# A change to a kernel

A Trainium2 kernel in raw Bass. Each change is traced through the code before it is run; then its result is given, and at the end why.

## The inputs

From the reference program:

~~~python
kernel_name = 'mk_xattn_seq_d1_seqx_r4_95ed9b'
~~~

The reference program's inputs, by name, type and shape:

~~~text
x: float32 [4, 512, 512]
ctx_2048: float32 [4, 512, 512]
mask_BxS2_bf1: bool [4, 512]
L0_xattn_ln1_w: float32 [512]
L0_xattn_ln1_b: float32 [512]
L0_xattn_q_w: float32 [512, 512]
L0_xattn_q_b: float32 [512]
L0_xattn_k_w: float32 [512, 512]
L0_xattn_k_b: float32 [512]
L0_xattn_v_w: float32 [512, 512]
L0_xattn_v_b: float32 [512]
L0_xattn_cproj_w: float32 [512, 512]
L0_xattn_cproj_b: float32 [512]
L0_xattn_ln2_w: float32 [512]
L0_xattn_ln2_b: float32 [512]
L0_xattn_fc_w: float32 [512, 2048]
L0_xattn_fc_b: float32 [2048]
L0_xattn_proj_w: float32 [2048, 512]
L0_xattn_proj_b: float32 [512]
~~~

## The kernel

This version passes the check below. Parts that the changes do not touch are left out, as marked.

~~~python
import concourse.bass as bass
from concourse import mybir
from contextlib import ExitStack
def cross_attention_block(nc: bass.Bass, x, ctxT, mask, vecs, q_w, k_w, v_w, c_w, c_b, fc_w, pj_w, pj_b, out):
    F32 = mybir.dt.float32
    R = mybir.dt.float32r
    U8 = mybir.dt.uint8
    ALU = mybir.AluOpType
    ACT = mybir.ActivationFunctionType
    AX = mybir.AxisListType
    B = 4
    SCALE = 1.0 / float(32 ** 0.5)
    EPS = 1e-5
    NS = 16
# ... lines 15 to 18 left out
    with ctx:
        def sb(name, shape, dt):
            return ctx.enter_context(nc.sbuf_tensor(name, shape, dt))
        with nc.sbuf_tensor("SUMS", [128, 4, 512], F32) as SUMS:
            pass
        BIG = sb("BIG", [128, 24576], R)
        with nc.sbuf_tensor("WK", [128, 8192], R) as WK:
            pass
        with nc.sbuf_tensor("Pt", [128, 6, 2, 512], F32) as Pt, nc.sbuf_tensor("HN", [128, 4, 512], F32) as HN:
            pass
        SLX = sb("SLX", [128, 8192], R)
        with nc.sbuf_tensor("RAWY", [128, 2, 4, 512], F32) as RAWY:
            pass
        YT0 = sb("YT0", [128, 2, 4, 512], R)
        with nc.sbuf_tensor("V", [128, 2, 4, 512], F32) as V:
            with nc.sbuf_tensor("CF", [128, 2, 4, 512], F32) as CF:
                pass
            with nc.sbuf_tensor("CV", [128, 2, 4, 512], R) as CV:
# ... lines 37 to 41 left out
        R1 = sb("R1", [128, 4, 512], F32)
# ... lines 43 to 48 left out
        vec = cols[:, 0:28].rearrange("p (v k) -> p v k", k=4)
# ... lines 50 to 67 left out
        AT = [part(BIG, 16384 + s * 2048, 4) for s in range(2)]
        YT = [YT0, YT1]
        LN = [HN, R0, R0, R0]
# ... lines 71 to 82 left out
        def bank(i):
            return ps[i // 2][:, i % 2, :]
        qs = nc.dram_tensor("qs", (NS, 2, 4, 32, 512), F32, kind="Internal").ap()
        ks = nc.dram_tensor("ks", (NS, 2, 4, 32, 512), F32, kind="Internal").ap()
        hd = nc.dram_tensor("hd", (16, 128, 512), F32, kind="Internal").ap()
        mk = nc.dram_tensor("mk", (B, 512), F32, kind="Internal").ap()
        on = nc.dram_tensor("on", (1, 512), F32, kind="Internal").ap()
# ... lines 90 to 94 left out
        raw = [RAWY[:, 0], RAWY[:, 1], R0[:, :, :], R1[:, :, :]]
        RAW_X = [(3, 0), (2, 1), (0, 2), (2, 2)]
        RAW_C = [(1, 0), (1, 1), (3, 1), (1, 2)]
# ... lines 98 to 107 stand in the diff
            for i in range(n):
                S[f"{name}{i}"] = ctx.enter_context(nc.semaphore(f"s_{name}{i}"))
        for i, parts in enumerate((4, 4, 2, 2)):
# ... lines 111 to 116 left out
            def wait_ge(self, name, n):
                if self.met.get(name, 0) < n:
                    self.eng.wait_ge(S[name], n)
                    self.met[name] = n
# ... lines 121 to 124 left out
        def evicted(b, n):
            return ("a_v", 4 * b + n + 1) if n < 4 else ("v_ql", 8 * b + n - 3)
        PARTS = {}
        def two_in_three_steps(i, u, v):
            PARTS[i] = ([(u, 0)], [(u, 1)], [(u, 2)])
            PARTS[i + 1] = ([(u, 3)], [], [(v, 0), (v, 1)])
# ... lines 131 to 138 stand in the diff
                if b < 2:
                    two_in_three_steps(16 * b + 26 + 3 * (c // 2), ("v", b + 2, c), ("v", b + 2, c + 1))
        ENDS = {i: u for i in PARTS for part in PARTS[i] for u, k in part if k == 3}
        UNITS = [ENDS[i] for i in range(NI) if i in ENDS]
        YT_STEPS = (50, 52, 54, 56)
        def ready(u):
            return "p_un", UNITS.index(u) + 1
        def left(u):
            kind, b, c = u
            return ("a_v" if kind == "v" else "v_cp", 4 * b + c + 1)
        EARLY = 6
        GROUPS = {i: EARLY + i for i in range(NI) if EARLY + i < 4 * NS}
        TURNS = {4 * q + 4 - EARLY: q for q in range(1, NS)}
        def plan_psum():
# ... lines 153 to 156 left out
            def ring_a(key):
                put(key, 4 + len(a) % 2, ("a_ra", len(a) + 1))
# ... lines 159 to 162 left out
            def group(n):
                for j in range(4):
                    ring_b(("s1", 4 * n + j))
# ... lines 166 to 174 left out
            place["pv"] = (6, last[6])
            for i in range(NI):
                s, kc = divmod(i, 4)
# ... lines 178 to 183 left out
                if i in YT_STEPS:
                    ring_b(("yt", YT_STEPS.index(i)))
                if i in GROUPS:
                    group(GROUPS[i])
                if kc == 1 and s:
                    ring_b(("sm", s - 1))
            put(("sm", NS - 1), 7, None)
# ... lines 191 to 193 left out
        def added(s, pair, hp):
            m = 2 * s + pair
            if hp and m >= 27:
                return "v_ac", m - 26
            return "g_ac", 2 * m + hp + 1 if m < 27 else m + 28
# ... lines 199 to 210 stand in the diff
            sp = Lane(eng)
            def load_raw(i, src, parts):
                m = 4 // parts
                for h in range(parts):
                    eng.dma_start(raw[i][:, m * h:m * h + m, :], src[:, m * h:m * h + m, :]).then_inc(S[f"d_raw{i}{h}"], 16)
            def store_qk(b, g, which):
# ... lines 217 to 219 left out
                for h, done in ((0, "a_qh"), (1, "v_ql")):
# ... lines 221 to 223 left out
            def load_stack(s):
                n = s % 3
                sem = S[f"d_st{n}"]
                qd, kd = STK[n][0].bitcast(F32), STK[n][1].bitcast(F32)
                if s < 3:
                    sp.wait_ge(*made(*((2, 7), (2, 11), (3, 7))[s]))
                    sp.wait_ge("d_on", 16)
                    for row in (qd[96:97], kd[97:98]):
                        eng.dma_start(row, on.rearrange("(o a) t -> o a t", a=1).broadcast_to([1, 4, 512])).then_inc(sem, 16)
                else:
                    sp.wait_ge("p_ra", last_s2(s - 3))
                sp.wait_ge(f"d_qk{s % 4}", 32 * (2 * (s // 4) + 2))
                sp.wait_ge("d_mk", 16)
                for r, h in ((0, 0), (32, 1), (64, 0)):
                    eng.dma_start(qd[r:r + 32], qs[s, h].rearrange("j d t -> d j t")).then_inc(sem, 16)
                for r, h in ((0, 0), (32, 0), (64, 1)):
                    eng.dma_start(kd[r:r + 32], ks[s, h].rearrange("j d t -> d j t")).then_inc(sem, 16)
                eng.dma_start(kd[96:97], mk[s // 4:s // 4 + 1].rearrange(
                    "o (a t) -> o a t", a=1).broadcast_to([1, 4, 512])).then_inc(sem, 16)
            def load_lead(s):
                n = s % 2
                if s < 2:
                    sp.wait_ge("p_tr", 12)
                elif s < 14:
                    sp.wait_ge("p_rb", RB[("s1", 16 * (s - 2) + 15)] + 1)
                else:
                    sp.wait_ge(*ready(("v", 3, 3)))
                sp.wait_ge(f"d_qk{s % 4}", 32 * (2 * (s // 4) + 2))
                for h, scr in ((0, qs), (1, ks)):
                    eng.dma_start(lead(s)[:, h, :].bitcast(F32), scr[s, 0].rearrange("j d t -> (j d) t")).then_inc(S[f"d_hi{n}"], 16)
            def load_mask(b):
                if b >= 2:
                    sp.wait_ge("v_rb", RB[("s1", 64 * (b - 1) - 1)] + 1)
                sp.wait_ge("d_mk", 16)
                eng.dma_start(FU[:, b % 2, :], mk[b].partition_broadcast(128)).then_inc(S[f"d_mb{b}"], 16)
            def store_max(q):
                sp.wait_ge("a_ra", RA[("mt", q)] + 1)
                eng.dma_start(STK[q % 3][0].bitcast(F32)[97:98, :, :], mT[:, :].bitcast(F32)).then_inc(S["d_m"], 16)
            def load_context(b):
                if b > 1:
                    sp.wait_ge(*ready(("v", b - 1, 3)))
                for k in range(4):
                    eng.dma_start(CF[:, 1, k, :], cv[b][:, k, :]).then_inc(S[f"d_cv{k}"], 16)
            def load_slab(f):
                n = f % 2
                if f < 2:
                    sp.wait_ge("p_pv", 48)
                else:
                    sp.wait_ge(*lows(f - 2))
                eng.dma_start(RW[:, n, 0:512].rearrange("p (k n) -> p k n", k=4),
                              kp(fc_w)[:, :, f * 128:(f + 1) * 128]).then_inc(S[f"d_w{n}"], 16)
                eng.dma_start(RW[:, n, 512:1024], pj_w[f * 128:(f + 1) * 128, :]).then_inc(S[f"d_w{n}"], 16)
            def ln2_load(b):
# ... lines 277 to 282 left out
                for c in range(4):
                    sp.wait_ge(f"d_hd{c}", 16 * (b + 1))
                    eng.dma_start(LN[b][:, c, :], hd[4 * b + c]).then_inc(S[f"d_h{c}"], 16)
# ... lines 286 to 298 left out
            eng.dma_start(on.rearrange("a (p c) -> (a p) c", c=32), ones[0:16, :]).then_inc(S["d_on"], 16)
            eng.dma_start(cbt[:, :], c_b.partition_broadcast(128)).then_inc(S["d_cb"], 16)
            sp.wait_ge("v_lo", 9)
# ... lines 302 to 315 stand in the diff
                    load_raw(3, cv[2], 2)
                if b == 1:
                    sp.wait_ge("g_lo", 5)
                    load_raw(1, cv[3], 2)
# ... lines 320 to 334 stand in the diff
                s, kc = divmod(i, 4)
                b = i // 16
                if kc == 0 and s >= 1 and s + 2 < NS:
                    load_stack(s + 2)
                if i in TURNS:
                    store_max(TURNS[i])
                if i % 16 == 0 and b < 3:
                    load_context(b + 1)
                if i in (1, 12, 28):
                    load_mask(1 + (1, 12, 28).index(i))
                if kc == 3 and s + 3 < NS:
                    load_lead(s + 3)
                if i - 1 in ENDS and ENDS[i - 1][0] == "c":
# ... lines 348 to 350 left out
                if i % 16 == 11:
                    for c in range(4):
                        if b == 0:
                            sp.wait_ge("v_wc", c + 1)
# ... lines 355 to 359 left out
                if i == 48:
                    load_slab(0)
                    load_slab(1)
                if i in SLABS:
# ... lines 364 to 378 stand in the diff
                    load_slab(i + 6)
                if i == 9:
                    load_slab(15)
# ... lines 382 to 394 left out
        def _(eng):
# ... lines 396 to 400 left out
            def psum(key):
# ... lines 402 to 404 left out
                return bank(bk)
            def first_V():
                for h in range(4):
                    pe.wait_ge("v_hi", h + 1)
                    pe.wait_ge("a_hi", h + 1)
# ... lines 410 to 415 left out
            def product(u, k):
# ... lines 417 to 419 left out
                if kind == "v":
                    pe.wait_ge("g_cv", 4 * b + k - 3)
                    ins = mm3(outp, [CV[:, h, k, cols_c] for h in range(2)], [w[:, k, :] for w in WV], k == 0, k == 3)
                else:
                    pe.wait_ge("v_wc", k + 1)
                    pe.wait_ge("a_ah", 4 * b + k + 1)
                    pe.wait_ge("g_al", 4 * b + k + 1)
# ... lines 427 to 429 left out
            def proj_T(b, g, which):
# ... lines 431 to 433 left out
                for h in range(2):
                    if which:
                        pe.wait_ge("v_hi", 5)
                        if h:
                            pe.wait_ge("a_hi", 7)
                        pe.wait_ge("g_lo", 2 + h)
                        pe.wait_ge("a_xh", 4 * b + 2 + 2 * h)
                        pe.wait_ge("g_xl", 4 * b + 2 + 2 * h)
                    else:
                        pe.wait_ge("a_hi", 5 + h)
                        if h:
                            pe.wait_ge("v_lo", 9)
                        else:
                            pe.wait_ge("g_lo", 1)
                        if b:
                            pe.wait_ge("a_hi", 6 + 2 * b + h)
                            pe.wait_ge("g_lo", 2 + 2 * b + h)
# ... lines 451 to 455 left out
            def x_turn(b):
                pe.wait_ge("cst", 2)
                pe.wait_ge("v_nm", 4 * (b + 1))
                for k in range(4):
                    if b:
                        pe.wait_ge("v_fu", 4 * (b - 1) + k + 1)
                    for c in range(4):
                        ins = eng.transpose(bank(k)[:, c * 128:(c + 1) * 128],
                                            raw[RAW_X[b][0]][:, c, k * 128:(k + 1) * 128], ident[:, :])
                    ins.then_inc(S["p_tr"], 1)
            def s1(group):
                s, qc = divmod(group, 4)
                pe.wait_ge(f"d_hi{s % 2}", 32 * (s // 2 + 1))
                psum(("s1", 4 * group + 3))
                for j in range(4):
                    r = slice(32 * j, 32 * j + 32)
                    eng.matmul(psum(("s1", 4 * group + j)), lead(s)[r, 0, qc * 128:(qc + 1) * 128], lead(s)[r, 1, :],
                               start=True, stop=True).then_inc(S["p_rb"], 1)
            def turn_maxima(q):
                pe.wait_ge("cst", 2)
                pe.wait_ge("v_rb", RB[("s1", 16 * q + 15)] + 1)
                bk = psum(("mt", q))
                eng.transpose(bk[0:16, 0:128], mx[:, q % 2, :], ident[:, :]).then_inc(S["p_ra"], 1)
            def s2(i, j):
                s, kc = divmod(i, 4)
# ... lines 481 to 486 left out
            def pv(i):
                s, kc = divmod(i, 4)
                b, g = divmod(s, 4)
                pe.wait_ge("a_ra", RA[("s2", i, 3)] + 1)
                pe.wait_ge("a_v", 4 * (b + 1))
                if kc == 0:
                    if s:
                        pe.wait_ge("a_pv", s)
                    else:
                        pe.wait_ge(*PSUM["pv"][1])
                for j in range(4):
                    r = (2 * i + j // 2) % 6
                    c = (4 * g + j) * 32
                    ins = eng.matmul(bank(6)[32 * j:32 * j + 32, :], V[:, b % 2, kc, c:c + 32], Pt[:, r, j % 2, :],
                                     start=kc == 0, stop=kc == 3)
                ins.then_inc(S["p_pv"], 1)
            def sums(s):
# ... lines 504 to 512 left out
                ins.then_inc(S["p_rb" if s < NS - 1 else "p_sm"], 1)
            def cproj(b, c, outp):
                pe.wait_ge("v_wc", 4)
                pe.wait_ge("a_ah", 4 * b + 4)
                pe.wait_ge("g_al", 4 * b + 4)
                for k in range(4):
                    ins = mm3(outp, [a[:, k, c * 128:(c + 1) * 128] for a in AT], [w[:, k, :] for w in WC], k == 0, k == 3)
                return ins
# ... lines 521 to 524 left out
            def fc(i):
# ... lines 526 to 529 left out
                pe.wait_ge("a_xh", 20 + 4 * b)
                pe.wait_ge("g_xl", 20 + 4 * b)
                if i < 2:
                    pe.wait_ge("a_ra", NA)
                else:
                    pe.wait_ge("a_g", i - 1)
                for k in range(4):
                    ins = mm3(bank(4 + i % 2), [sl[h][:, k * 128:(k + 1) * 128] for h in range(2)],
                              [Y[:, h, k, :] for h in range(2)], k == 0, k == 3)
                ins.then_inc(S["p_fc"], 1)
            def pj(i):
                b, f = divmod(i, NF)
                sl = slab(f)
                pe.wait_ge("v_hl", i + 1)
                for c in range(4):
                    if f == 0:
                        if b:
                            pe.wait_ge("v_o", 4 * (b - 1) + c + 1)
                        else:
                            pe.wait_ge("a_ra", NA)
                            pe.wait_ge("v_rb", NB)
                    mm3(bank(c), [HR[:, i % 2, h, c * 128:(c + 1) * 128] for h in range(2)], [sl[2], sl[3]],
                        f == 0, f == NF - 1).then_inc(S["p_pr"], 1)
            first_V()
            for b in range(B):
                for g in range(4):
# ... lines 556 to 573 stand in the diff
                s2(i, 0)
                s2(i, 1)
                for u, k in first:
# ... lines 577 to 579 left out
                if i in YT_STEPS:
                    k = YT_STEPS.index(i)
                    pe.wait_ge("v_nm", 20)
                    y_turn(0, k, psum(("yt", k))).then_inc(S["p_rb"], 1)
                if i in GROUPS and i not in PARTS:
                    s1(GROUPS[i])
                s2(i, 2)
                s2(i, 3)
                for u, k in second:
# ... lines 589 to 598 stand in the diff
            for i in range(NJ + 1):
                b, f = divmod(i, NF)
                if i < NJ:
                    fc(i)
                if i == 0:
# ... lines 604 to 616 stand in the diff
                    if b == 0 and k < 2:
                        pe.wait_ge("v_cp", 12 + 4 - k)
                    else:
                        pe.wait_ge("v_fu", 16 + 4 * b + k - 1)
                    y_turn(b + 1, k, bank(6 + f % 2)).then_inc(S["p_ym"], 1)
        @block.scalar
        def _(eng):
            act = Lane(eng)
            def split_ctx(b):
# ... lines 626 to 628 left out
                for h in range(2):
                    act.wait_ge(f"d_raw{i}{h}", 16 * (n + 1))
                    eng.activation(CT[b % 2][0][:, 2 * h:2 * h + 2, :], raw[i][:, 2 * h:2 * h + 2, :],
                                   ACT.Copy).then_inc(S["a_hi"], 1)
            def x_high(b):
                for k in range(4):
                    act.wait_ge("v_fu", 4 * b + k + 1)
                    eng.activation(XT[b % 2][0][:, k, :], R2[:, k, :], ACT.Copy).then_inc(S["a_xh"], 1)
            def qk_high(b, g, which):
# ... lines 638 to 640 left out
                act.wait_ge("d_vec", 16)
# ... lines 642 to 644 left out
                eng.activation(QK[n][:, 0, :], bank(PSUM[u][0]), ACT.Identity,
                               bias=vec[:, 3 - which, g:g + 1]).then_inc(S["a_qh"], 1)
            def copy_maxima(q):
# ... lines 648 to 651 left out
                eng.activation(mT[:, :], bank(PSUM[("mt", q)][0])[0:16, 0:128], ACT.Copy, scale=-1.0).then_inc(S["a_ra"], 1)
            def exp(i, j):
# ... lines 654 to 658 left out
                else:
                    act.wait_ge("p_pv", i - 2)
                    act.wait_ge(*added((i - 3) // 4, (i - 3) % 4 // 2, j // 2))
# ... lines 662 to 678 stand in the diff
            def copy_v(u):
                kind, b, c = u
                act.wait_ge(*ready(u))
                if b >= 2:
                    act.wait_ge("p_pv", 16 * (b - 1))
                eng.activation(V[:, b % 2, c, :], bank(PSUM[u][0]), ACT.Copy).then_inc(S["a_v"], 1)
            def context_high(b, k):
                act.wait_ge(f"d_cv{k}", 16 * b)
                eng.activation(CV[:, 0, k, :], CF[:, 1, k, :], ACT.Copy).then_inc(S["a_cv"], 1)
            def gelu(i):
                b, f = divmod(i, NF)
                n = i % 2
                g = HN[:, n, :] if i < 12 else R1[:, n, :]
                act.wait_ge("p_fc", i + 1)
# ... lines 693 to 699 stand in the diff
            eng.dma_start(cols[:, :], vecs).then_inc(S["d_vec"], 16)
            for h in range(4):
                act.wait_ge(f"d_raw1{h}", 16)
                eng.activation(CT[0][0][:, h:h + 1, :], raw[1][:, h:h + 1, :], ACT.Copy).then_inc(S["a_hi"], 1)
            for h in range(2):
                act.wait_ge(f"d_raw2{h}", 16)
                eng.activation(WKQ[0][:, 2 * h:2 * h + 2, :], raw[2][:, 2 * h:2 * h + 2, :], ACT.Copy).then_inc(S["a_hi"], 1)
            act.wait_ge("d_raw01", 32)
            eng.activation(WKQ[2][:, 2:4, :], raw[0][:, 2:4, :], ACT.Copy).then_inc(S["a_hi"], 1)
            for b in range(B):
                for c in range(4 if b == 0 else 0):
                    act.wait_ge(*made(0, c))
                    eng.activation(V[:, 0, c, :], bank(PSUM[(0, c)][0]), ACT.Copy).then_inc(S["a_v"], 1)
                for g in range(4):
                    if b == 0 and g == 2:
                        x_high(0)
                    qk_high(b, g, 0)
                if b < 3:
                    split_ctx(b + 1)
                    if b:
                        x_high(b + 1)
                for g in range(4):
# ... lines 722 to 729 stand in the diff
                exp(i, 0)
                exp(i, 1)
                if i in TURNS:
                    copy_maxima(TURNS[i])
                if kc == 1 and s:
# ... lines 735 to 737 left out
                if i in ENDS and ENDS[i][0] == "v":
                    copy_v(ENDS[i])
                if i >= 5 and kc == 3 and (s - 1) % 4:
                    split_out(s - 1)
                if i >= 5 and kc == 2 and (s - 2) % 4 == 0:
                    split_out(s - 2)
                if b < 3 and i % 16 in (3, 4, 6, 7):
                    context_high(b + 1, (3, 4, 6, 7).index(i % 16))
                if i in YT_STEPS:
                    k = YT_STEPS.index(i)
                    act.wait_ge("v_rb", RB[("yt", k)] + 1)
                    eng.activation(YT0[:, 0, k, :], turned(k), ACT.Copy).then_inc(S["a_xh"], 1)
                if 1 <= i <= 4:
                    act.wait_ge("d_wc", 16)
                    for n in range(4):
                        act.wait_ge(f"d_qk{n}", 256)
                    eng.activation(WC[0][:, i - 1, :], R2[:, i - 1, :], ACT.Copy).then_inc(S["a_wc"], 1)
            copy_pv(NS - 1)
            for i in range(NJ):
                b, f = divmod(i, NF)
                gelu(i)
                if i == 0:
                    split_out(NS - 1)
                if b + 1 < B and 11 <= f < 15:
# ... lines 762 to 767 left out
                    eng.activation(YT[(b + 1) % 2][:, 0, k, :], FU[:, k % 2, :], ACT.Copy).then_inc(S["a_xh"], 1)
        @block.vector
        def _(eng):
            dve = Lane(eng)
            def statistics(src, slot, n, c):
                eng.bn_stats(st[:, c, :], src[:, c, :]).then_inc(S["v_bn"], 1)
            def variances(slot, n):
# ... lines 775 to 778 left out
                eng.tensor_scalar(ve[:, slot, :], mv[:, slot, :, 1], EPS, None, ALU.add).then_inc(S["v_ve"], 1)
            def norm(src, slot, n, c):
                dve.wait_ge("g_rs", n + 1)
                eng.tensor_scalar(src[:, c, :], src[:, c, :], mv[:, slot, c, 0:1], rs[:, slot, c:c + 1],
                                  ALU.subtract, ALU.mult).then_inc(S["v_nm"], 1)
# ... lines 784 to 791 left out
            def x_affine(b):
                dve.wait_ge("d_vec", 16)
                if b == 0:
                    dve.wait_ge("d_mk", 16)
                if b >= 2:
                    dve.wait_ge(*made(b - 2, 11))
                for k in range(4):
                    dve.wait_ge("p_tr", 4 * b + k + 1)
                    if b:
                        dve.wait_ge("g_xl", 4 * (b - 1) + k + 1)
                    eng.tensor_scalar(R2[:, k, :], bank(k), vec[:, 0, k:k + 1], vec[:, 1, k:k + 1],
                                      ALU.mult, ALU.add).then_inc(S["v_fu"], 1)
            def qk_low(b, g, which):
                kq = 8 * b + 4 * which + g
                u = (b, 4 + 4 * which + g)
                dve.wait_ge("d_vec", 16)
                dve.wait_ge("a_qh", kq + 1)
                eng.scalar_tensor_tensor(
                    out=QK[kq % 4][:, 1, :], in0=bank(PSUM[u][0]), scalar=vec[:, 3 - which, g:g + 1],
                    in1=QK[kq % 4][:, 0, :].bitcast(F32), op0=ALU.add, op1=ALU.subtract).then_inc(S["v_ql"], 1)
            def maximum(tile):
                s, n = divmod(tile, 16)
                qc, j = divmod(n, 4)
                dve.wait_ge("p_rb", RB[("s1", tile)] + 1)
                if s >= 2:
                    dve.wait_ge("p_ra", RA[("mt", s - 2)] + 1)
                dve.wait_ge(f"d_mb{s // 4}", 16)
                scores = bank(PSUM[("s1", tile)][0])
                eng.tensor_tensor_reduce(out=scores, in0=scores, in1=FU[:, s // 4 % 2, :], scale=1.0, scalar=-3.4e38, op0=ALU.add,
                                         op1=ALU.max, accum_out=mx[:, s % 2, 4 * j + qc:4 * j + qc + 1]).then_inc(S["v_rb"], 1)
            def residual(u):
                kind, b, c = u
                dve.wait_ge(*ready(u))
                dve.wait_ge("g_xc", 4 * b + c + 1)
                eng.tensor_tensor(R2[:, c, :], bank(PSUM[u][0]), R2[:, c, :], ALU.add).then_inc(S["v_cp"], 1)
            def divide_a(s):
                dve.wait_ge(*summed(s))
                eng.transpose(R1[:, 1, :], bank(PSUM[("sm", s)][0])).then_inc(S["v_rb" if s < NS - 1 else "v_t1"], 1)
            def divide_b(s):
# ... lines 831 to 844 stand in the diff
                dve.wait_ge(f"d_w{n}", 32 * (f // 2 + 1))
                if f < 1:
                    dve.wait_ge(*ready(("v", 3, 3)))
                elif f < 3:
                    dve.wait_ge("p_ra", last_s2(13))
                elif f < 5:
                    dve.wait_ge("p_ra", last_s2(14))
                elif f < 6:
                    dve.wait_ge("p_ra", NA)
                else:
                    dve.wait_ge("p_pv", NI)
                    dve.wait_ge(*added(NS - 1, 1, 0))
                    dve.wait_ge(*added(NS - 1, 1, 1))
                if f == 8:
                    dve.wait_ge("p_sm", 1)
                if 11 <= f < 15:
                    dve.wait_ge("p_cp", 4)
                if f == 15:
# ... lines 863 to 869 stand in the diff
            for h in range(4):
                dve.wait_ge(f"d_raw0{h}", 16)
                eng.tensor_copy(WV[0][:, h:h + 1, :], raw[0][:, h:h + 1, :]).then_inc(S["v_hi"], 1)
                dve.wait_ge("v_hi", h + 1)
                eng.tensor_tensor(WV[1][:, h:h + 1, :], raw[0][:, h:h + 1, :], WV[0][:, h:h + 1, :].bitcast(F32),
                                  ALU.subtract).then_inc(S["v_lo"], 1)
                dve.wait_ge(f"d_raw1{h}", 16)
                dve.wait_ge("a_hi", h + 1)
                eng.tensor_tensor(CT[0][1][:, h:h + 1, :], raw[1][:, h:h + 1, :], CT[0][0][:, h:h + 1, :].bitcast(F32),
                                  ALU.subtract).then_inc(S["v_lo"], 1)
            dve.wait_ge("d_raw21", 16)
            dve.wait_ge("a_hi", 6)
            eng.tensor_tensor(WKQ[1][:, 2:4, :], raw[2][:, 2:4, :], WKQ[0][:, 2:4, :].bitcast(F32),
                              ALU.subtract).then_inc(S["v_lo"], 1)
# ... lines 884 to 886 left out
            eng.tensor_scalar(mf, R2[0:4, 0, 0:128].bitcast(U8), 1.0, None, ALU.subtract).then_inc(S["v_mf"], 1)
            dve.wait_ge("v_mf", 1)
            eng.tensor_scalar(mf, mf, 2.0 ** 127, None, ALU.mult).then_inc(S["v_mf"], 1)
            dve.wait_ge("d_raw00", 32)
            eng.tensor_copy(WKQ[2][:, 0:2, :], raw[0][:, 0:2, :]).then_inc(S["v_hi"], 1)
            for b in range(B):
                if 0 < b < 3:
                    x_norm(b + 1)
                for g in range(4):
                    if b == 0 and g == 2:
# ... lines 897 to 921 stand in the diff
                    if k >= 2:
                        dve.wait_ge("g_xl", 16 + k - 1)
                    eng.tensor_scalar(turned(k), bank(PSUM[("yt", k)][0]), vec[:, 5, k:k + 1], vec[:, 6, k:k + 1],
                                      ALU.mult, ALU.add).then_inc(S["v_rb"], 1)
                if i in ENDS and ENDS[i][0] == "c":
                    residual(ENDS[i])
                if i in GROUPS:
                    for j in range(4):
                        maximum(4 * GROUPS[i] + j)
                if i >= 54 and kc % 2:
                    r = (2 * i + 1) % 6
                    dve.wait_ge("a_ra", RA[("s2", i, 3)] + 1)
                    dve.wait_ge(*summed(s - 1))
                    eng.tensor_tensor(pair_sums(s)[kc // 2][:, 2:4, :], Pt[:, (r - 2) % 6, :, :], Pt[:, r, :, :],
                                      ALU.add).then_inc(S["v_ac"], 1)
                if 1 <= i <= 4:
# ... lines 938 to 953 stand in the diff
                if i < NJ:
                    n = i % 2
                    g = HN[:, n, :] if i < 12 else R1[:, n, :]
                    dve.wait_ge("a_g", i + 1)
# ... lines 958 to 961 left out
                    eng.tensor_copy(HR[:, n, 0, :], g).then_inc(S["v_hh"], 1)
                    dve.wait_ge("v_hh", i + 1)
                    eng.tensor_tensor(HR[:, n, 1, :], g, HR[:, n, 0, :].bitcast(F32), ALU.subtract).then_inc(S["v_hl"], 1)
# ... lines 965 to 978 stand in the diff
                if 1 <= i < 10:
                    split_slab(i + 5)
                if i == 13:
                    split_slab(15)
                if i < NJ and b + 1 < B:
                    if 3 <= f < 7:
                        dve.wait_ge(f"d_h{f - 3}", 16 * (b + 2))
                        statistics(R0, (b + 1) % 2, 5 + b, f - 3)
                    if f == 6:
                        variances((b + 1) % 2, 5 + b)
                    if 7 <= f < 11:
                        norm(R0, (b + 1) % 2, 5 + b, f - 7)
                    if 11 <= f < 15:
                        k = f - 11
                        dve.wait_ge("p_ym", 4 * b + k + 1)
                        dve.wait_ge("g_xl", 16 + 4 * b + k + 3)
                        eng.tensor_scalar(FU[:, k % 2, :], bank(6 + f % 2), vec[:, 5, k:k + 1], vec[:, 6, k:k + 1],
                                          ALU.mult, ALU.add).then_inc(S["v_fu"], 1)
        @block.gpsimd
        def _(eng):
            pool = Lane(eng)
            def low(dst, src, high, name):
                eng.tensor_tensor(dst, src, high.bitcast(F32), ALU.subtract).then_inc(S[name], 1)
            def root(slot, n):
                pool.wait_ge("cst", 4)
                pool.wait_ge("v_ve", n + 1)
                eng.tensor_tensor(rs[:, slot, :], ve[:, slot, :], mh[:, :], ALU.pow).then_inc(S["g_rs"], 1)
            def x_low(b):
                for k in range(4):
                    pool.wait_ge("a_xh", 4 * b + k + 1)
                    low(XT[b % 2][1][:, k, :], R2[:, k, :], XT[b % 2][0][:, k, :], "g_xl")
            def ctx_low(b):
                i = RAW_C[b][0]
                for h in range(2):
                    pool.wait_ge("a_hi", 6 + 2 * b + h)
                    low(CT[b % 2][1][:, 2 * h:2 * h + 2, :], raw[i][:, 2 * h:2 * h + 2, :],
                        CT[b % 2][0][:, 2 * h:2 * h + 2, :], "g_lo")
            def context_low(b, k):
# ... lines 1017 to 1024 stand in the diff
                    pool.wait_ge(*summed(11))
                low(YT[b % 2][:, 1, k, :], FU[:, k % 2, :] if b else turned(k), YT[b % 2][:, 0, k, :], "g_xl")
            def slab_low(f):
                sl = slab(f)
                for h in range(2):
                    pool.wait_ge("v_sh", 2 * f + h + 1)
                    low(sl[2 * h + 1], RW[:, f % 2, 512 * h:512 * h + 512], sl[2 * h], "g_sl")
# ... lines 1032 to 1037 left out
            pool.wait_ge("a_hi", 5)
            low(WKQ[1][:, 0:2, :], raw[2][:, 0:2, :], WKQ[0][:, 0:2, :], "g_lo")
            root(0, 0)
            pool.wait_ge("v_hi", 5)
            low(WKQ[3][:, 0:2, :], raw[0][:, 0:2, :], WKQ[2][:, 0:2, :], "g_lo")
            pool.wait_ge("a_hi", 7)
            low(WKQ[3][:, 2:4, :], raw[0][:, 2:4, :], WKQ[2][:, 2:4, :], "g_lo")
# ... lines 1045 to 1049 left out
                root(b % 2, b)
                ctx_low(b)
                x_low(b)
# ... lines 1053 to 1058 stand in the diff
                        pool.wait_ge("a_ra", RA[("s2", i, 2 * hp + 1)] + 1)
                        if s == 0:
                            pool.wait_ge("p_tr", 16)
# ... lines 1062 to 1065 left out
                        eng.tensor_tensor(pair_sums(s)[kc // 2][:, 2 * hp:2 * hp + 2, :], Pt[:, (r - 2) % 6, :, :], Pt[:, r, :, :],
                                          ALU.add).then_inc(S["g_ac"], 1)
                if i >= 5 and kc == 3 and (s - 1) % 4:
                    out_low(s - 1)
                if i >= 5 and kc == 2 and (s - 2) % 4 == 0:
                    out_low(s - 2)
                if b < 3 and i % 16 in (4, 6, 8):
                    for k in {4: (0, 1), 6: (2,), 8: (3,)}[i % 16]:
                        context_low(b + 1, k)
                if i in YT_STEPS:
                    y_low(0, YT_STEPS.index(i))
                if 12 <= i % 16:
                    c = i % 16 - 12
# ... lines 1079 to 1093 stand in the diff
                    slab_low(15)
                if f == (8 if b == 0 else 3):
                    for c in range(4):
                        pool.wait_ge("d_pb", 16)
                        pool.wait_ge(f"d_hb{c}", 16 * (b + 1))
                        eng.tensor_tensor(R2[:, c, :], R2[:, c, :], cbt[:, :], ALU.add).then_inc(S["g_hb"], 1)
# ... lines 1100 to 1128 left out
~~~

## The check

Each version is built for the chip and then run in the instruction-level simulator with its race detector on. The run must end, and the outputs must be finite and agree with the reference within bounds. A version can fail by a data race, a semaphore race, a deadlock, NaN or inf, wrong values, a read of memory that it has not written, or a refusal by the build. The simulator fills memory that was never written with NaN and refuses most reads of bytes that still belong to an earlier tile.

## Change 1, to the kernel above

~~~diff
--- before.py
+++ after.py
@@ -98,10 +98,10 @@
         S = {}
         for name in ("cst",
                      "p_pj", "p_un", "p_tr", "p_ra", "p_rb", "p_pv", "p_sm", "p_cp", "p_ym", "p_fc", "p_pr",
-                     "a_hi", "a_cv", "a_v", "a_qh", "a_xh", "a_ra", "a_pv", "a_ab", "a_ah", "a_wc", "a_g",
+                     "a_hi", "a_cv", "a_v", "a_qh", "a_xh", "a_ra", "a_pv", "a_ah", "a_wc", "a_g",
                      "v_hi", "v_lo", "v_bn", "v_ag", "v_ve", "v_nm", "v_mf", "v_fu", "v_ql", "v_rb", "v_t1", "v_rc",
-                     "v_t2", "v_at", "v_wc", "v_ac", "v_sh", "v_sl", "v_hh", "v_hl", "v_o", "v_cp",
-                     "g_rs", "g_lo", "g_cv", "g_xl", "g_ac", "g_al", "g_xc", "g_sl", "g_hb",
+                     "v_t2", "v_wc", "v_ac", "v_sh", "v_sl", "v_hh", "v_hl", "v_o", "v_cp",
+                     "g_rs", "g_lo", "g_cv", "g_xl", "g_ac", "g_at", "g_al", "g_xc", "g_sl", "g_hb",
                      "d_vec", "d_m8", "d_mk", "d_on", "d_cb", "d_pb", "d_wc", "d_m"):
             S[name] = ctx.enter_context(nc.semaphore("s_" + name))
         for name, n in (("d_st", 3), ("d_qk", 4), ("d_xr", 4), ("d_hd", 4), ("d_h", 4), ("d_hb", 4), ("d_o", 4), ("d_cv", 4), ("d_w", 2), ("d_hi", 2), ("d_mb", 4)):
@@ -131,8 +131,9 @@
             PARTS[i + 2] = ([(v, 2)], [(v, 3)], [])
         for c in range(4):
             u = ("v", 1, c)
-            PARTS[8 + 2 * c] = ([(u, 0)], [(u, 1)], [])
-            PARTS[9 + 2 * c] = ([(u, 2)], [(u, 3)], [])
+            PARTS[4 + 3 * c] = ([(u, 0)], [(u, 1)], [])
+            PARTS[5 + 3 * c] = ([(u, 2)], [], [])
+            PARTS[6 + 3 * c] = ([(u, 3)], [], [])
         for b in range(3):
             for c in (0, 2):
                 two_in_three_steps(16 * b + 20 + 3 * (c // 2), ("c", b, c), ("c", b, c + 1))
@@ -199,12 +200,12 @@
         def summed(s):
             return ("p_rb", RB[("sm", s)] + 1) if s < NS - 1 else ("p_sm", 1)
         def lows(f):
-            return ("v_sl", 2 * f - 2) if 2 <= f < 5 else ("g_sl", 2 * f + 2 if f < 2 else 2 * f - 4)
+            return ("v_sl", 2 * f - 2) if f in (2, 3) else ("g_sl", 2 * f + 2 if f < 2 else 2 * f - 2)
         def stacked(s):
             return 32 + 112 * (s // 3 + 1)
         def last_s2(s):
             return RA[("s2", 4 * s + 3, 3)] + 1
-        SLABS = (50, 56, 57, 60)
+        SLABS = (50, 56, 57, 60, 61)
         block = ctx.enter_context(nc.Block())
         @block.sync
         def _(eng):
@@ -302,14 +303,9 @@
             sp.wait_ge("g_lo", 1)
             load_raw(2, xv[1], 2)
             for b in range(B):
-                if b == 3:
-                    load_stack(1)
                 for g in range(4):
                     store_qk(b, g, 0)
                 if b == 2:
-                    load_mask(0)
-                    load_lead(0)
-                    load_lead(1)
                     load_stack(0)
                 if b == 0:
                     sp.wait_ge("p_tr", 4)
@@ -320,15 +316,19 @@
                     sp.wait_ge("p_tr", 8)
                     load_raw(2, xv[3], 2)
                 if b == 3:
-                    load_stack(2)
+                    store_max(0)
+                    load_stack(1)
                 for g in range(4):
-                    if b == 3 and g == 2:
-                        store_max(0)
                     store_qk(b, g, 1)
                     if b == 0 and g == 1:
                         sp.wait_ge("g_lo", 3)
                         load_raw(0, xv[2], 2)
+                if b == 1:
+                    load_mask(0)
+                    load_lead(0)
+                    load_lead(1)
             load_lead(2)
+            load_stack(2)
             sp.wait_ge("g_xl", 16)
             eng.dma_start(R2[:, :, :], kp(c_w)).then_inc(S["d_wc"], 16)
             for i in range(NI):
@@ -364,15 +364,14 @@
                     load_slab(SLABS.index(i) + 2)
             sp.wait_ge("g_xc", 16)
             eng.dma_start(cbt[:, :], pj_b.partition_broadcast(128)).then_inc(S["d_pb"], 16)
-            load_slab(6)
             for i in range(NJ + 1):
                 b, f = divmod(i, NF)
                 if i >= 1 and f == 0:
                     for c in range(4):
                         sp.wait_ge("v_o", 4 * (b - 1) + c + 1)
                         eng.dma_start(ov[4 * (b - 1) + c], R2[:, c, :]).then_inc(S[f"d_o{c}"], 16)
-                if 2 <= i < 6:
-                    c = i - 2
+                if 4 <= i < 8:
+                    c = i - 4
                     sp.wait_ge("v_cp", 12 + c + 1)
                     eng.dma_start(hd[12 + c], R2[:, c, :]).then_inc(S[f"d_hd{c}"], 16)
                 if 1 <= i < 9:
@@ -556,18 +555,20 @@
                     if b == 0 and g == 2:
                         x_turn(0)
                     proj_T(b, g, 0)
-                    if b == 3:
-                        s1(g)
+                    if b == 3 and g < 3:
+                        s1(2 + g)
                 if 0 < b < 3:
                     x_turn(b + 1)
                 for g in range(4):
-                    if b == 3 and g == 1:
+                    if b == 3 and g == 0:
                         turn_maxima(0)
                     proj_T(b, g, 1)
-                    if b == 0 and g == 1:
-                        x_turn(1)
-                    if b == 3 and g < 2:
-                        s1(4 + g)
+                    if b == 2 and g >= 2:
+                        s1(g - 2)
+                    if b == 3 and g == 0:
+                        s1(5)
+                if b == 0:
+                    x_turn(1)
             for i in range(NI):
                 s, kc = divmod(i, 4)
                 first, second, third = PARTS.get(i, ((), (), ()))
@@ -589,10 +590,10 @@
                     product(u, k)
                 if i in GROUPS and i in PARTS:
                     s1(GROUPS[i])
+                if i:
+                    pv(i - 1)
                 if kc == 1 and s:
                     sums(s - 1)
-                if i:
-                    pv(i - 1)
                 for u, k in third:
                     product(u, k)
             pv(NI - 1)
@@ -604,13 +605,13 @@
                     sums(NS - 1)
                 if i >= 1:
                     pj(i - 1)
-                if 2 <= i < 6:
-                    if i < 4:
+                if 3 <= i < 7:
+                    if i < 5:
                         pe.wait_ge("a_pv", NS)
                         pe.wait_ge("v_t1", 1)
                     else:
-                        pe.wait_ge("v_cp", 12 + i - 3)
-                    cproj(3, i - 2, bank(6 + i % 2)).then_inc(S["p_cp"], 1)
+                        pe.wait_ge("v_cp", 12 + i - 4)
+                    cproj(3, i - 3, bank(6 + i % 2)).then_inc(S["p_cp"], 1)
                 if i < NJ and b + 1 < B and 11 <= f < 15:
                     k = f - 11
                     pe.wait_ge("v_nm", 16 + 4 * (b + 1) + 4)
@@ -662,17 +663,14 @@
                 eng.activation(Pt[:, r, j % 2, :], bank(PSUM[("s2", i, j)][0]), ACT.Exp, scale=SCALE).then_inc(S["a_ra"], 1)
             def split_out(s):
                 b, g = divmod(s, 4)
-                ta = R1[:, 3, :]
-                act.wait_ge("v_at", s + 1)
-                eng.activation(ta, ta, ACT.Identity, bias=vec[:, 4, g:g + 1]).then_inc(S["a_ab"], 1)
-                act.wait_ge("a_ab", s + 1)
+                act.wait_ge("g_at", s + 1)
                 if g == 0:
                     act.wait_ge(*(ready(("c", b - 1, 3)) if b else made(3, 11)))
-                eng.activation(AT[0][:, g, :], ta, ACT.Copy).then_inc(S["a_ah"], 1)
+                eng.activation(AT[0][:, g, :], R1[:, 3, :], ACT.Identity, bias=vec[:, 4, g:g + 1]).then_inc(S["a_ah"], 1)
             def copy_pv(s):
                 act.wait_ge("p_pv", 4 * s + 4)
                 if s:
-                    act.wait_ge("v_at", s)
+                    act.wait_ge("g_at", s)
                 else:
                     act.wait_ge("g_lo", 7)
                 eng.activation(R1[:, 0, :], bank(6), ACT.Copy).then_inc(S["a_pv"], 1)
@@ -693,7 +691,7 @@
                 if i < 2:
                     act.wait_ge("p_rb", RB[("yt", 3)] + 1)
                 elif i in (12, 13):
-                    act.wait_ge("v_at", NS)
+                    act.wait_ge("g_at", NS)
                 else:
                     act.wait_ge("v_hl", i - 1)
                 eng.activation(g, bank(4 + i % 2), ACT.Gelu_apprx_tanh, bias=fcb[:, f:f + 1]).then_inc(S["a_g"], 1)
@@ -722,8 +720,8 @@
                     if b == 3 and g == 2:
                         copy_maxima(0)
                     qk_high(b, g, 1)
-                    if b == 0 and g == 1:
-                        x_high(1)
+                if b == 0:
+                    x_high(1)
             for i in range(NI):
                 s, kc = divmod(i, 4)
                 b = i // 16
@@ -831,14 +829,10 @@
                 dve.wait_ge(*(("v_rb", RB[("sm", s)] + 1) if s < NS - 1 else ("v_t1", 1)))
                 eng.reciprocal(rc[:, :], R1[:, 1, 0:512:32]).then_inc(S["v_rc"], 1)
                 dve.wait_ge("v_rc", s + 1)
+                if s:
+                    dve.wait_ge("g_at", s)
                 eng.transpose(R1[:, 2, :].rearrange("p (a b) -> p a b", b=32),
                               rc[:, :].rearrange("p (a o) -> p a o", o=1).broadcast_to([128, 16, 32])).then_inc(S["v_t2"], 1)
-            def divide_c(s):
-                dve.wait_ge("v_t2", s + 1)
-                dve.wait_ge("a_pv", s + 1)
-                if s:
-                    dve.wait_ge("g_al", s)
-                eng.tensor_tensor(R1[:, 3, :], R1[:, 0, :], R1[:, 2, :], ALU.mult).then_inc(S["v_at"], 1)
             def split_slab(f):
                 sl = slab(f)
                 n = f % 2
@@ -863,7 +857,7 @@
                     dve.wait_ge("v_hl", 12)
                 for h in range(2):
                     eng.tensor_copy(sl[2 * h], RW[:, n, 512 * h:512 * h + 512]).then_inc(S["v_sh"], 1)
-                    if 2 <= f < 5:
+                    if f in (2, 3):
                         dve.wait_ge("v_sh", 2 * f + h + 1)
                         eng.tensor_tensor(sl[2 * h + 1], RW[:, n, 512 * h:512 * h + 512], sl[2 * h].bitcast(F32),
                                           ALU.subtract).then_inc(S["v_sl"], 1)
@@ -897,25 +891,26 @@
                         x_affine(0)
                         x_norm(1)
                     qk_low(b, g, 0)
-                    if b == 3:
+                    if b == 3 and g < 3:
                         for j in range(4):
-                            maximum(4 * g + j)
+                            maximum(8 + 4 * g + j)
                 if 0 < b < 3:
                     x_affine(b + 1)
                 for g in range(4):
                     qk_low(b, g, 1)
-                    if b == 0 and g == 1:
-                        x_affine(1)
-                    if b == 3 and g < 2:
+                    if b == 2 and g >= 2:
                         for j in range(4):
-                            maximum(16 + 4 * g + j)
+                            maximum(4 * (g - 2) + j)
+                    if b == 3 and g == 0:
+                        for j in range(4):
+                            maximum(20 + j)
+                if b == 0:
+                    x_affine(1)
             for i in range(NI):
                 s, kc = divmod(i, 4)
                 if kc == 2 and s:
                     divide_a(s - 1)
                     divide_b(s - 1)
-                if kc == 3 and s:
-                    divide_c(s - 1)
                 if i in YT_STEPS:
                     k = YT_STEPS.index(i)
                     dve.wait_ge("p_rb", RB[("yt", k)] + 1)
@@ -938,16 +933,15 @@
                     dve.wait_ge("a_wc", i)
                     eng.tensor_tensor(WC[1][:, i - 1, :], R2[:, i - 1, :], WC[0][:, i - 1, :].bitcast(F32),
                                       ALU.subtract).then_inc(S["v_wc"], 1)
-                if 30 <= i < 34:
-                    dve.wait_ge(f"d_h{i - 30}", 16)
-                    statistics(HN, 0, 4, i - 30)
-                if i == 34:
+                if 36 <= i < 40:
+                    dve.wait_ge(f"d_h{i - 36}", 16)
+                    statistics(HN, 0, 4, i - 36)
+                if i == 40:
                     variances(0, 4)
-                if i in (36, 38, 40, 42):
-                    norm(HN, 0, 4, (i - 36) // 2)
+                if 43 <= i < 47:
+                    norm(HN, 0, 4, i - 43)
                 if i in SLABS:
                     split_slab(SLABS.index(i))
-            split_slab(4)
             split_slab(5)
             for i in range(NJ + 1):
                 b, f = divmod(i, NF)
@@ -965,14 +959,13 @@
                 if i == 0:
                     divide_a(NS - 1)
                     divide_b(NS - 1)
-                    divide_c(NS - 1)
                 if i >= 1 and f == 0:
                     for c in range(4):
                         dve.wait_ge("p_pr", 4 * (i - 1) + c + 1)
                         dve.wait_ge("g_hb", 4 * (b - 1) + c + 1)
                         eng.tensor_tensor(R2[:, c, :], bank(c), R2[:, c, :], ALU.add).then_inc(S["v_o"], 1)
-                if 2 <= i < 6:
-                    c = i - 2
+                if 3 <= i < 7:
+                    c = i - 3
                     dve.wait_ge("p_cp", c + 1)
                     dve.wait_ge("g_xc", 12 + c + 1)
                     eng.tensor_tensor(R2[:, c, :], bank(6 + i % 2), R2[:, c, :], ALU.add).then_inc(S["v_cp"], 1)
@@ -1017,8 +1010,16 @@
                 pool.wait_ge("a_cv", 4 * b + k - 3)
                 low(CV[:, 1, k, :], CF[:, 1, k, :], CV[:, 0, k, :], "g_cv")
             def out_low(s):
+                pool.wait_ge("d_vec", 16)
                 pool.wait_ge("a_ah", s + 1)
-                low(AT[1][:, s % 4, :], R1[:, 3, :], AT[0][:, s % 4, :], "g_al")
+                eng.scalar_tensor_tensor(out=AT[1][:, s % 4, :], in0=R1[:, 3, :], scalar=vec[:, 4, s % 4:s % 4 + 1],
+                                         in1=AT[0][:, s % 4, :].bitcast(F32), op0=ALU.add, op1=ALU.subtract).then_inc(S["g_al"], 1)
+            def divide_c(s):
+                pool.wait_ge("v_t2", s + 1)
+                pool.wait_ge("a_pv", s + 1)
+                if s:
+                    pool.wait_ge("a_ah", s)
+                eng.tensor_tensor(R1[:, 3, :], R1[:, 0, :], R1[:, 2, :], ALU.mult).then_inc(S["g_at"], 1)
             def y_low(b, k):
                 pool.wait_ge("a_xh", 16 + 4 * b + k + 1)
                 if b == 0:
@@ -1053,6 +1054,8 @@
             for i in range(NI):
                 s, kc = divmod(i, 4)
                 b = i // 16
+                if kc == 3 and s:
+                    divide_c(s - 1)
                 if kc % 2:
                     for hp in range(2 if i < 54 else 1):
                         r = (2 * i + hp) % 6
@@ -1079,15 +1082,16 @@
                     pool.wait_ge("d_cb", 16)
                     pool.wait_ge(f"d_xr{c}", 16 * (b + 1))
                     eng.tensor_tensor(R2[:, c, :], R2[:, c, :], cbt[:, :], ALU.add).then_inc(S["g_xc"], 1)
-                if i == 34:
+                if i == 41:
                     root(0, 4)
-                if i in SLABS[:2]:
+                if i in SLABS and SLABS.index(i) not in (2, 3):
                     slab_low(SLABS.index(i))
-            slab_low(5)
             for i in range(NJ):
                 b, f = divmod(i, NF)
                 if i == 0:
+                    divide_c(NS - 1)
                     out_low(NS - 1)
+                    slab_low(5)
                 if 1 <= i < 10:
                     slab_low(i + 5)
                 if i == 13:
~~~

### Trace

1. The diff, hunk by hunk.
- Semaphores: `a_ab` and `v_at` go, `g_at` comes.
- `PARTS`: the four ("v", 1, c) units move from two trips at 8+2c and 9+2c to three trips at 4+3c, 5+3c and 6+3c.
- `lows`, `SLABS`: `v_sl` now covers slabs 2 and 3; slab 4 joins the loop at i = 61.
- SP prologue: `load_stack`, `load_mask(0)`, `load_lead` and `store_max(0)` move; `load_slab(6)` goes; the hd stores go from 2..5 to 4..7.
- PE prologue: s1 groups 0..5 and `x_turn(1)` move. PE loop: `pv(i - 1)` comes before `sums(s - 1)`. Tail: `cproj` moves one trip later.
- ACT: `split_out` becomes one activation of R1[:, 3] with bias; `copy_pv` and `gelu` wait on `g_at`; `x_high(1)` moves.
- DVE: `divide_c` is removed, `divide_b` gets a `g_at` wait, `maximum` and `x_affine(1)` move, and the LN statistics and norms move.
- Pool: `divide_c` is added, `out_low` becomes a `scalar_tensor_tensor`, and `root(0, 4)` and the `slab_low` calls move.

2. Names. The removed `a_ab` and `v_at` have their printed waits in `split_out`, `copy_pv` and `gelu`, all rewritten. `g_at` is incremented only in `divide_c`, once per s, so it reaches 16 = NS. The waits at NS in `gelu` match that total.

3. Pool `divide_c(s)`. It reads R1[:, 0] after `a_pv` >= s+1 and R1[:, 2] after `v_t2` >= s+1, and writes R1[:, 3]. All three are SBUF, so the rule against PSUM operands on this engine is kept. The removed wait was `g_al` >= s, for the earlier reader `out_low(s-1)`. Is that reader still ahead?
- s = 0: `divide_c(0)` at i = 7, `out_low(0)` at i = 10, `divide_c(1)` at i = 11.
- s = 4: `divide_c(4)` at i = 23, `out_low(4)` at i = 26, `divide_c(5)` at i = 27.
- The reader is now on Pool too, earlier in program order. The Trainium skill's GPSIMD page says each core keeps to its own 16 partitions and starts instruction N+1 after its share of N, so a same-partition overwrite follows the read.
- The ACT reader is covered by `a_ah` >= s.

4. R1[:, 0] and R1[:, 2] as overwritten buffers. `copy_pv(s)` waits `g_at` >= s, and `divide_b(s)` waits `g_at` >= s before its transpose into R1[:, 2]. Both wait for `divide_c(s-1)`, the last reader. Closed.

5. `out_low`. AT[0] becomes R1[:, 3] + bias rounded, and AT[1] becomes (R1[:, 3] + bias) - AT[0]. The same sum is split, with the `vec[:, 4, s % 4]` column on both sides, and `pool.wait_ge("d_vec", 16)` covers the cols load. Values agree.

6. `PARTS`, c = 0. The entries are:
- `PARTS[4]` = ([(u, 0)], [(u, 1)], [])
- `PARTS[5]` = ([(u, 2)], [], [])
- `PARTS[6]` = ([(u, 3)], [], [])

with u = ("v", 1, 0). A "v" product waits `pe.wait_ge("g_cv", 4 * b + k - 3)`; for b = 1 this is 1, 2, 3, 4 for k = 0..3. Are those counts reachable at the new trips?

7. Producers of `g_cv`. ACT runs `context_high(b + 1, (3, 4, 6, 7).index(i % 16))`, so a_cv 1, 2, 3, 4 come at i = 3, 4, 6, 7. Pool runs `{4: (0, 1), 6: (2,), 8: (3,)}[i % 16]`, so g_cv 1 and 2 come at i = 4, g_cv 3 at i = 6 and g_cv 4 at i = 8. The diff changes neither line.

8. Trip i = 4. The first list (k = 0) needs g_cv 1, which needs ACT's trip 3 and Pool's trip 4; Pool's kc is 0, so no sum precedes it. The second list (k = 1) is after `s2(4, 2)` and `s2(4, 3)`, so ACT can finish its four exps of trip 4 and run `context_high(1, 1)`. This trip can pass.

9. Trip i = 5. PE order is `s2(i, 0)`, `s2(i, 1)`, the loop over `first`, then `s2(i, 2)`, `s2(i, 3)`. The first list holds (u, 2), so PE waits for g_cv 3 before `s2(5, 2)` and `s2(5, 3)` are issued.

10. Can Pool reach g_cv 3 without those two? At i = 5, kc = 1, so `if kc % 2` holds. With hp = 1 the wait is `pool.wait_ge("a_ra", RA[("s2", i, 2 * hp + 1)] + 1)`, key ("s2", 5, 3). That count is made by `exp(5, 3)`, which reads the bank written by `s2(5, 3)`. Pool therefore stays in trip 5 and cannot run `context_low(1, 2)` in trip 6.

11. The cycle is: PE's product (u, 2) waits for Pool's `context_low(1, 2)`; Pool waits for ACT's `exp(5, 3)`; ACT waits for PE's `s2(5, 3)`; that matmul stands behind the product on PE. Could another `g_cv` increment open it? The only printed one is in `context_low`, and its only printed call is at residues 4, 6 and 8. The old placement had k = 2 first at i = 9, after Pool's trip 8, which is why it did not block. The body around `product` is partly left out, but its printed wait and its place before `s2(i, 2)` decide this.

12. Trip i = 6 would want g_cv 4 from Pool's trip 8, whose trip 7 needs `exp(7, 3)`: a second cycle of the same kind, behind the first.

13. Remaining places, briefly.
- `pv` before `sums`: pv(4s) waits `a_pv` >= s; `copy_pv(s-1)` needs `p_pv` 4s, given by pv(4s-1) in the trip before. No cycle, and the `p_rb` order of s1 and sm is unchanged.
- Prologue: groups 0, 1 (b = 2), 2, 3, 4 (b = 3), then 5 match between `s1` and `maximum` (tiles 0..7, 8..19, 20..23). The planner's matching order is left out.
- `lows`: g_sl gets 2 each from slabs 0, 1, 4, 5..., so slab 4 ends at 6 = 2·4-2. The count agrees.
- LN: norms at 43..46 follow the root at 41 and precede the first YT step at 50.

14. Weighing. The rewritten divide and split chains are ordered by `g_at` and `a_ah`. The moved v-units are not fed in time: PE at trip 5 blocks on g_cv 3, on every schedule, before any output is formed. The forecast is a circular wait between PE, ACT and Pool.

Verdict before the run: it deadlocks (chance of passing: 3 in 100).

### Result

The version was refused by the build.

~~~text
ValueError: I-7619: Engine Pool is invalid for TensorScalarPtr instruction. Must be DVE. A scalar_tensor_tensor runs only on the Vector engine (DVE), and the compiler refuses the program. Use nc.vector.scalar_tensor_tensor
  line 1130, in kernel: cross_attention_block(nc, *args)
  line 990, in cross_attention_block: @block.gpsimd
  line 1074, in _: out_low(s - 2)
  line 1015, in out_low: eng.scalar_tensor_tensor(out=AT[1][:, s % 4, :], in0=R1[:, 3, :], scalar=vec[:, 4, s % 4:s % 4 + 1],
~~~

## Trying a fix

The message says that a `scalar_tensor_tensor` (TensorScalarPtr) runs only on DVE and was given to Pool. Line 1015 is that instruction in `out_low`; line 1074 is its call `out_low(s - 2)`, 990 the Pool block and 1130 the outer call. The change put it in place of `low(...)` when it dropped the in-place bias on ACT. A repair must form the biased value with instructions that Pool takes: an in-place `tensor_tensor` add of the broadcast column after `a_ah`, a wait, then `low`. ACT keeps its single activation. The refusal also hides the cycle of trace steps 9 to 12: trips 5 and 6 need `g_cv` 3 and 4, which Pool gives at 6 and 8. Feeding them earlier keeps the new `PARTS`.

~~~diff
--- before.py
+++ after.py
@@ -102,5 +102,5 @@
                      "v_hi", "v_lo", "v_bn", "v_ag", "v_ve", "v_nm", "v_mf", "v_fu", "v_ql", "v_rb", "v_t1", "v_rc",
                      "v_t2", "v_wc", "v_ac", "v_sh", "v_sl", "v_hh", "v_hl", "v_o", "v_cp",
-                     "g_rs", "g_lo", "g_cv", "g_xl", "g_ac", "g_at", "g_al", "g_xc", "g_sl", "g_hb",
+                     "g_rs", "g_lo", "g_cv", "g_xl", "g_ac", "g_at", "g_ab", "g_al", "g_xc", "g_sl", "g_hb",
                      "d_vec", "d_m8", "d_mk", "d_on", "d_cb", "d_pb", "d_wc", "d_m"):
             S[name] = ctx.enter_context(nc.semaphore("s_" + name))
@@ -740,6 +740,6 @@
                 if i >= 5 and kc == 2 and (s - 2) % 4 == 0:
                     split_out(s - 2)
-                if b < 3 and i % 16 in (3, 4, 6, 7):
-                    context_high(b + 1, (3, 4, 6, 7).index(i % 16))
+                if b < 3 and i % 16 in (2, 3, 4, 5):
+                    context_high(b + 1, (2, 3, 4, 5).index(i % 16))
                 if i in YT_STEPS:
                     k = YT_STEPS.index(i)
@@ -1013,6 +1013,8 @@
                 pool.wait_ge("d_vec", 16)
                 pool.wait_ge("a_ah", s + 1)
-                eng.scalar_tensor_tensor(out=AT[1][:, s % 4, :], in0=R1[:, 3, :], scalar=vec[:, 4, s % 4:s % 4 + 1],
-                                         in1=AT[0][:, s % 4, :].bitcast(F32), op0=ALU.add, op1=ALU.subtract).then_inc(S["g_al"], 1)
+                eng.tensor_tensor(R1[:, 3, :], R1[:, 3, :], vec[:, 4, s % 4:s % 4 + 1].broadcast_to([128, 512]),
+                                  ALU.add).then_inc(S["g_ab"], 1)
+                pool.wait_ge("g_ab", s + 1)
+                low(AT[1][:, s % 4, :], R1[:, 3, :], AT[0][:, s % 4, :], "g_al")
             def divide_c(s):
                 pool.wait_ge("v_t2", s + 1)
@@ -1073,6 +1075,6 @@
                 if i >= 5 and kc == 2 and (s - 2) % 4 == 0:
                     out_low(s - 2)
-                if b < 3 and i % 16 in (4, 6, 8):
-                    for k in {4: (0, 1), 6: (2,), 8: (3,)}[i % 16]:
+                if b < 3 and i % 16 in (4, 6):
+                    for k in {4: (0, 1, 2), 6: (3,)}[i % 16]:
                         context_low(b + 1, k)
                 if i in YT_STEPS:
~~~

Pool now runs two `tensor_tensor` instructions, with the add ordered after ACT's read by `a_ah` and before the subtraction by `g_ab`. `g_cv` 3 needs only ACT's trip 4, and `g_cv` 4 needs ACT's trip 5 and Pool's trip 5, both ahead of the products that wait. The semaphore total returns to that of the passing version. The remaining risk is the moved prologue: its bank plan and the buffers behind `load_mask(0)` rest on left-out lines. Chance of passing: 66 in 100.

The patched version failed with a data race.

~~~text
RaceCondition: Single-core race (core 0)
WRITE(R1) without proper synchronization with prior op READ(R1) which is Pool instruction #55, but this WRITE is only synchronized with Pool instructions through #54.
Prior Instruction I-7621 :  PL TensorTensor wait:S[s_g_ab]>=1 out=[dt.float32r@BIG_set+18432:[[24576, 128], [1, 512]]] in=[dt.float32@R1_set+1536:[[2048, 128], [1, 512]], dt.float32@BIG_set+16384:[[24576, 128], [1, 512]]] op=AluOpType.subtract  update:S[s_g_al]++1
Current Instruction I-7624 :  PL TensorTensor wait:S[s_a_pv]>=2 out=[dt.float32@R1_set+1536:[[2048, 128], [1, 512]]] in=[dt.float32@R1_set:[[2048, 128], [1, 512]], dt.float32@R1_set+1024:[[2048, 128], [1, 512]]] op=AluOpType.mult  update:S[s_g_at]++1
~~~

### A second try, on top of the first

The run shows that the refusal is gone and that a data race it hid now shows; whether the `g_cv` cycle is closed throughout remains open. I-7621 is the subtraction in `out_low(0)`: it reads R1[:, 3] (offset 1536) and raises `g_al`. I-7624 is `divide_c(1)`, which overwrites those bytes after waits on `v_t2`, `a_pv` and `a_ah`. Pool has waited for its own add through `g_ab`, instruction #54, but never for #55. Trace step 3 accepted program order there; the check requires completion. The fault came with the move of `divide_c` to Pool, which replaced the wait `g_al` >= s by `a_ah` >= s. Restoring `g_al` orders the write after the reader, and after ACT's read as well, since `out_low(s - 1)` waits for `a_ah` >= s.

~~~diff
--- before.py
+++ after.py
@@ -1021,5 +1021,5 @@
                 pool.wait_ge("a_pv", s + 1)
                 if s:
-                    pool.wait_ge("a_ah", s)
+                    pool.wait_ge("g_al", s)
                 eng.tensor_tensor(R1[:, 3, :], R1[:, 0, :], R1[:, 2, :], ALU.mult).then_inc(S["g_at"], 1)
             def y_low(b, k):
~~~

Before each `divide_c(s)` Pool has issued `out_low` for 0 to s-1, so `g_al` reaches s without help from a later instruction: no new cycle. The other reused quarters of R1 wait on `g_at`, which this write raises. A later fault can still be hidden, since the race came at s = 1, about trip 11 of 64: the moved slabs, the LN trips and the tail have yet to be checked by a run. Chance of passing: 72 in 100.

The patched version passed the check.

The version passed, so the check accepts the three mends together; the context hunk was never tested alone, and the version was not run on a chip. The refusal and the race are cured; the cost is a second Pool instruction per `out_low`. "A repair must" is too strong: ACT's in-place bias would serve. "`g_cv` 3 needs only ACT's trip 4" omits Pool's trip 4, and `g_cv` 4 comes in Pool's trip 6, once its trip 5 is done. "The other reused quarters" is false for R1[:, 1]: `divide_a` has no `g_at` wait.

## Why change 1 failed

The rule comes from the build: `scalar_tensor_tensor` belongs to the Vector engine, whatever its shapes and waits. In the starting kernel ACT had already added the bias in R1[:, 3], so `out_low` was a plain `tensor_tensor` and needed no scalar operand.

The second rule comes from the race detector: an overwrite by a compute instruction must be ordered by waits, direct or through another engine, after its last reader's completion, even on the same engine, where an explicit drain between them serves too. `divide_c` had that in its wait on `g_al` while it stood on DVE.

On a chip. The build refuses this version, so no program exists and nothing reaches a chip.

The trace in hindsight. Step 5 stopped short. It checked that `out_low` computes the same sum and that `vec` is loaded, and closed with "Values agree". That Pool may run `scalar_tensor_tensor` was assumed. Step 3 tested legality only for `divide_c` and only for PSUM. In the starting kernel as printed the one use of this instruction is `qk_low` on the vector engine, while Pool uses `tensor_tensor`. That contrast raised the question but did not answer it: the rule comes from the message.

Step 3 also dropped `g_al` too easily. It found `out_low` earlier in Pool's program order and took that as enough, but for these two instructions the detector counts only a completion that a wait or an explicit drain covers. Its point that each Q7 core keeps to its own 16 partitions holds for these two instructions, and no run shows a chip meeting this race; the restored wait is what the detector asks for. Step 14 repeated the slip when it called the chains ordered by `g_at` and `a_ah`.

Step 14 ranked the cycle of steps 9 to 11 first, but a refusal precedes any run. No run showed the cycle, yet it holds on the printed lines. The patched version removes it: `context_high` moves to residues 2 to 5, and `context_low` to residue 4 for k = 0, 1 and 2 and residue 6 for k = 3.

To carry over. When a change moves work to another engine or merges two operations into one, check each new instruction against what that engine may run before checking its values and waits; `scalar_tensor_tensor` on Pool is refused. Then keep each overwrite ordered after the completion of the buffer's last reader, by a wait on that reader or by another wait that covers it, even when that reader is now on the same engine, where an explicit drain serves too.
